# A change to a kernel

A Trainium2 kernel in raw Bass. Each change is traced through the code before it is run; then its result is given, and at the end why.

## The inputs

From the reference program:

~~~python
kernel_name = 'mk_dlrm_tower_d1_rec_r8_1a7abc'
~~~

The reference program's inputs, by name, type and shape:

~~~text
dense_ctx: float32 [512, 16]
ids: int32 [512, 39]
tbl_0: float32 [12500, 16]
tbl_1: float32 [12500, 16]
tbl_2: float32 [1250, 16]
tbl_3: float32 [1250, 16]
tbl_4: float32 [1000, 16]
tbl_5: float32 [1000, 16]
tbl_6: float32 [1250, 16]
tbl_7: float32 [125000, 16]
tbl_8: float32 [12500, 16]
tbl_9: float32 [1250, 16]
tbl_10: float32 [1250, 16]
tbl_11: float32 [1000, 16]
tbl_12: float32 [1250, 16]
tbl_13: float32 [1250, 16]
tbl_14: float32 [125000, 16]
tbl_15: float32 [1000, 16]
tbl_16: float32 [12500, 16]
tbl_17: float32 [1250, 16]
tbl_18: float32 [1250, 16]
tbl_19: float32 [125000, 16]
tbl_20: float32 [125000, 16]
tbl_21: float32 [1250, 16]
tbl_22: float32 [12500, 16]
tbl_23: float32 [12500, 16]
tbl_24: float32 [125000, 16]
tbl_25: float32 [12500, 16]
tbl_26: float32 [12500, 16]
tbl_27: float32 [12500, 16]
tbl_28: float32 [1250, 16]
tbl_29: float32 [125000, 16]
tbl_30: float32 [12500, 16]
tbl_31: float32 [125000, 16]
tbl_32: float32 [1000, 16]
tbl_33: float32 [1000, 16]
tbl_34: float32 [125000, 16]
tbl_35: float32 [1250, 16]
tbl_36: float32 [125000, 16]
tbl_37: float32 [125000, 16]
tbl_38: float32 [12500, 16]
W_top1: float32 [400, 512]
b_top1: float32 [512]
W_top2: float32 [512, 256]
b_top2: float32 [256]
W_top3: float32 [256, 1]
L0_rec_W0: float32 [128, 1521]
L0_rec_b0: float32 [128]
L0_rec_W1: float32 [128, 4992]
L0_rec_b1: float32 [128]
L0_rec_W2: float32 [128, 4992]
L0_rec_b2: float32 [128]
~~~

## The kernel

This version passes the check below.

~~~python
from contextlib import ExitStack
import numpy as np
import concourse.bass as bass
from concourse import mybir
F32 = mybir.dt.float32
F32R = mybir.dt.float32r
I32 = mybir.dt.int32
U32 = mybir.dt.uint32
ALU = mybir.AluOpType
ACT = mybir.ActivationFunctionType
AX = mybir.AxisListType
P = 128
B, F, D, H = 512, 39, 16, 128
FI, FO = 4, -(-F // 4)
FP = FI * FO
F1 = F + 1
CB = P // FI
COLS = CB * D
CHUNKS = B // CB
GB = P // D
GROUPS = CB // GB
R0 = F + 1
K0 = 3 * R0
T0 = (F // 2 + 1 + 2) // 3
SEGMENTS = 4
FT = P // D
HID1, HID2, DENSE = 512, 256, 16
XT = 4
W1_PARTS = 3
C_MASK = 0
C_ID = C_MASK + GB
C_ALL = C_ID + P
JB = 4
OWNERS = "ADADAADADA"
BLOCKS = len(OWNERS)
HALF = BLOCKS // 2
NA, ND = OWNERS.count("A"), OWNERS.count("D")
NA0, ND0 = OWNERS[:HALF].count("A"), OWNERS[:HALF].count("D")
YA, YD = 4, 2
assert NA * GROUPS % YA == 0 and ND * GROUPS % YD == 0 and JB * BLOCKS >= F > JB * (BLOCKS - 1)
CHAINS = 2
STEPS = JB * ND
S_HALF = JB * NA0
S_CHAIN = F - STEPS
S_SUM = S_CHAIN + CHAINS
SLOTS = S_SUM + 1
L0_TILES, L0_PRODS = 4, 2
L0_AFTER = ((0, 3), (0, 8), (1, 3), (1, 8), (2, 3), (2, 8), (3, 1))
L0_AFTER_0 = ((1, 3), (1, 6), (1, 9), (2, 2), (2, 5), (2, 8), (3, 1))
G_AFTER, TURN_1 = 6, (0, 8)
DIAG_AFTER = {0: 0, 2: 1, 4: 2, 6: 3}
def lay_after(prev):
    return (0, 1) if prev else (2, 1)
def turn_after(prev):
    return (2, 1) if prev else (3, 1)
def segments(i):
    ends = [F - 3 * i + F * u for u in range(SEGMENTS - 1)]
    return [((3 * i + a) % F, a, b) for a, b in zip([0] + ends, ends + [K0])]
def fields_of(q):
    return range(JB * q, min(JB * q + JB, F))
def slot_of(q):
    return JB * OWNERS[:q].count("A")
def uses_before(i, ring, x):
    if i >= ring:
        return T0 * x + i - ring + 1
    return 0 if isinstance(x, int) and x == 0 else T0 * (x - 1) + range(i, T0, ring)[-1] + 1
def wait_done(engine, semaphore, count):
    if not (isinstance(count, int) and count <= 0):
        engine.wait_ge(semaphore, count)
def build(nc, a):
    ctx = ExitStack()
    with ctx:
        def sb(name, shape, dt=F32):
            return ctx.enter_context(nc.sbuf_tensor(name, shape, dt))
        def ps(name, shape=(P, 512), dt=F32):
            return ctx.enter_context(nc.psum_tensor(name, list(shape), dt))
        def sem(name):
            return ctx.enter_context(nc.semaphore(name))
        const = sb("const", [P, C_ALL])
        rows = sb("rows", [P, CHUNKS, FO], I32)
        first_row = sb("first_row", [P, FO], I32)
        emb = sb("emb", [P, 2, FO * D])
        xt = sb("xt", [P, 2, P])
        x0 = sb("x0", [F, COLS])
        x0t = sb("x0t", [P, XT, GROUPS * F1])
        w0 = sb("w0", [K0, T0, H])
        w1h = sb("w1h", [P, F * H], F32R)
        w1l = sb("w1l", [P, F * H], F32R)
        w2 = sb("w2", [P, F, H])
        x0a = sb("x0a", [K0, COLS])
        tiles = sb("tiles", [K0, L0_TILES, COLS])
        prod0 = sb("prod0", [K0, L0_PRODS, COLS])
        x1 = sb("x1", [P, COLS])
        x1h = sb("x1h", [P, COLS], F32R)
        x1l = sb("x1l", [P, COLS], F32R)
        prods = sb("prods", [P, H, SLOTS])
        b1 = sb("b1", [P, H])
        chain = sb("chain", [P, CHAINS, H])
        x2t = sb("x2t", [P, GROUPS, H])
        diag = sb("diag", [P, 2, GB, F1])
        gram = sb("gram", [P, F1, B])
        z = sb("z", [P, 2, B])
        wt3 = sb("wt3", [P, HID2 // P])
        bias = sb("bias", [P, 2])
        bias2d = sb("bias2d", [P, 1])
        bt1 = sb("bt1", [P, HID1 // P])
        bt2 = sb("bt2", [P, HID2 // P])
        y = sb("y", [1, B])
        w0ab = gram[0:K0, 0:4, :].rearrange("p j b -> p (j b)")[:, 0:2 * T0 * H].rearrange("p (i n) -> p i n", i=2)
        after = prods[:, :, :].rearrange("p h s -> p (h s)")
        assert SLOTS * H >= 2 * HID1 + HID1 // P * HID2
        wt1 = after[:, 0:2 * HID1].rearrange("p (i n) -> p i n", i=2)
        wt2 = after[:, 2 * HID1:2 * HID1 + HID1 // P * HID2].rearrange("p (i n) -> p i n", i=HID1 // P)
        wt1_0, wt1d, dense = x1[:, :], x0a[0:DENSE, :], tiles[0:DENSE, 0, :]
        h1, h2 = gram[:, 0:4, :], gram[:, 4:6, :]
        scratch = nc.dram_tensor("x0_rows", (CHUNKS, FP, COLS), F32, kind="Internal").ap()
        acc0, misc = ps("acc0"), ps("misc")
        ya = [ps(f"ya{i}") for i in range(YA)]
        yd = [ps(f"yd{i}") for i in range(YD)]
        ids_in, const_in, w0_in, w2_in = (sem(n) for n in ("ids_in", "const_in", "w0_in", "w2_in"))
        w1_in = [sem(f"w1_in{i}") for i in range(W1_PARTS)]
        bias_in, mlp0_in, mlp_in, out_done = sem("bias_in"), sem("mlp0_in"), sem("mlp_in"), sem("out_done")
        gathered = [sem(f"gathered{i}") for i in range(2)]
        tile_in = [sem(f"tile_in{i}") for i in range(L0_TILES)]
        bias2d_ready = sem("bias2d_ready")
        w0_ready = sem("w0_ready")
        w1h_ready, w1_split = sem("w1h_ready"), sem("w1_split")
        rows_ready = sem("rows_ready")
        ones_ready = sem("ones_ready")
        x0_in = sem("x0_in")
        lay_done, x0_ready = sem("lay_done"), sem("x0_ready")
        scratch_in = sem("scratch_in")
        x0a_in = sem("x0a_in")
        prod0_ready, l0_done = sem("prod0_ready"), sem("l0_done")
        x1_ready = sem("x1_ready")
        x1h_front, x1h_back = sem("x1h_front"), sem("x1h_back")
        x1_front, x1_back = sem("x1_front"), sem("x1_back")
        z_sums = sem("z_sums")
        ya_ready, yd_ready = sem("ya_ready"), sem("yd_ready")
        ya_used, yd_used = sem("ya_used"), sem("yd_used")
        sums_done = sem("sums_done")
        x0t_done, x0t_ready = sem("x0t_done"), sem("x0t_ready")
        diag_ready = sem("diag_ready")
        g_done, g_ready = sem("g_done"), sem("g_ready")
        tail_mm, tail_act = sem("tail_mm"), sem("tail_act")
        FRONT, BACK = slice(0, (GROUPS - 1) * P), slice((GROUPS - 1) * P, COLS)
        def chunk_rows(c):
            return scratch[bass.ds(c, 1), :, :].rearrange("c r n -> (c r) n")
        def turned(c):
            return x0t[:, bass.ds(c & (XT - 1), 1), :].rearrange("p c n -> p (c n)")
        w1_raw = w2[:, :, :].rearrange("p j h -> p (j h)")
        def w1_part(i):
            return slice(i * F // W1_PARTS * H, (i + 1) * F // W1_PARTS * H)
        def load_x0a(engine, x):
            for u in range(3):
                engine.dma_start(x0a[u * R0:(u + 1) * R0, :], chunk_rows(x)[0:R0, :]).then_inc(x0a_in, 16)
        def load_tile(engine, x, i):
            wait_done(engine, prod0_ready, uses_before(i, L0_TILES, x))
            for row, a, b in segments(i):
                engine.dma_start(tiles[a:b, i % L0_TILES, :],
                                 chunk_rows(x)[row:row + b - a, :]).then_inc(tile_in[i % L0_TILES], 16)
        def multiply0(engine, x, i):
            if i == 0:
                engine.wait_ge(x0a_in, 3 * 16 * (x + 1))
            slot = i % L0_TILES
            engine.wait_ge(tile_in[slot], 16 * SEGMENTS * (x * len(range(slot, T0, L0_TILES)) + i // L0_TILES + 1))
            wait_done(engine, l0_done, uses_before(i, L0_PRODS, x))
            engine.tensor_tensor(prod0[:, i % L0_PRODS, :], tiles[:, slot, :], x0a[:, :],
                                 ALU.mult).then_inc(prod0_ready, 1)
        hid, hid2 = (acc0, ya[0], ya[1], ya[2]), (yd[1], ya[3])
        block = ctx.enter_context(nc.Block())
        @block.sync
        def _(sp):
            def load_x0(x):
                sp.wait_ge(scratch_in, 2 * 16 * (x + 1))
                wait_done(sp, x0t_done, x)
                sp.dma_start(x0[:, :], chunk_rows(x)[0:F, :]).then_inc(x0_in, 16)
            def load_layer0(x, nxt):
                sp.wait_ge(scratch_in, 2 * 16 * (x + 1))
                wait_done(sp, prod0_ready, T0 * x)
                load_x0a(sp, x)
                for i in range(T0 - 1):
                    load_tile(sp, x, i)
                if nxt:
                    load_x0(x + 1)
                load_tile(sp, x, T0 - 1)
            sp.dma_start(rows[:, :, :], a["ids"]).then_inc(ids_in, 16)
            sp.dma_start(first_row[:, :], a["first_row"]).then_inc(ids_in, 16)
            sp.dma_start(const[:, :], a["const"]).then_inc(const_in, 16)
            sp.dma_start(w0ab, a["w0ab"]).then_inc(w0_in, 16)
            for i, name in enumerate(("b0", "b2")):
                sp.dma_start(bias[:, i:i + 1], a[name].rearrange("(p o) -> p o", o=1)).then_inc(bias_in, 16)
            sp.dma_start(b1[:, :], a["b1"].rearrange("(o h) -> o h", o=1).to_broadcast([P, H])
                         ).then_inc(bias_in, 16)
            for i in range(W1_PARTS):
                sp.dma_start(w1_raw[:, w1_part(i)], a["w1"].rearrange("p j h -> p (j h)")[:, w1_part(i)]
                             ).then_inc(w1_in[i], 16)
            sp.wait_ge(scratch_in, 2 * 16)
            load_tile(sp, 0, 0)
            load_x0(0)
            load_tile(sp, 0, 2)
            for i in range(L0_TILES, T0):
                load_tile(sp, 0, i)
            load_x0(1)
            load_layer0(1, True)
            sp.wait_ge(w1_split, W1_PARTS)
            sp.dma_start(w2[:, :, :], a["w2"]).then_inc(w2_in, 16)
            for x in range(2, CHUNKS):
                load_layer0(x, x + 1 < CHUNKS)
            sp.dma_start(wt3[:, :], a["w_top3"]).then_inc(mlp_in, 16)
            sp.dma_start(bt1[:, :], a["b_top1"]).then_inc(mlp_in, 16)
            sp.dma_start(bt2[:, :], a["b_top2"]).then_inc(mlp_in, 16)
            sp.wait_ge(prod0_ready, T0 * CHUNKS)
            sp.dma_start(wt1d, a["W_top1"][3 * H:, :]).then_inc(mlp0_in, 16)
            sp.dma_start(dense, a["dense_t"]).then_inc(mlp0_in, 16)
            sp.wait_ge(x1_back, CHUNKS)
            sp.wait_ge(z_sums, CHUNKS)
            sp.dma_start(wt1_0, a["W_top1"][0:H, :]).then_inc(mlp0_in, 16)
            sp.wait_ge(sums_done, 2 * GROUPS * CHUNKS)
            sp.dma_start(wt1, a["W_top1"][H:3 * H, :].rearrange("(i p) n -> p i n", p=P)).then_inc(mlp_in, 16)
            sp.dma_start(wt2, a["W_top2"].rearrange("(i p) n -> p i n", p=P)).then_inc(mlp_in, 16)
            sp.wait_ge(tail_act, 8)
            sp.dma_start(a["out"].rearrange("b o -> o b"), y[:, :]).then_inc(out_done, 16)
            sp.wait_ge(out_done, 16)
        @block.gpsimd
        def _(pool):
            def gather(c, fo_range):
                wait_done(pool, lay_done, c - 1)
                for fo in fo_range:
                    pool.indirect_dma_start(
                        emb[:, c % 2, fo * D:(fo + 1) * D], None, a["tables"],
                        bass.IndirectOffsetOnAxis(ap=rows[:, c, fo:fo + 1].bitcast(U32), axis=0),
                    ).then_inc(gathered[c % 2], 16)
            def block_diagonal(c, g):
                n = GROUPS * c + g
                pool.wait_ge(x0t_ready, c + 1)
                wait_done(pool, g_done, n - 1)
                row = x0t[:, c % XT, g * F1:(g + 1) * F1].rearrange("p (o j) -> p o j", o=1)
                mask = const[:, C_MASK:C_MASK + GB].rearrange("p (b o) -> p b o", o=1)
                pool.tensor_tensor(diag[:, n % 2, :, :], row.to_broadcast([P, GB, F1]),
                                   mask.to_broadcast([P, GB, F1]), ALU.mult).then_inc(diag_ready, 1)
            pool.wait_ge(ids_in, 2 * 16)
            base = first_row[:, :].rearrange("p (o f) -> p o f", o=1).to_broadcast([P, CHUNKS, FO])
            pool.tensor_tensor(rows[:, :, :], rows[:, :, :], base, ALU.add).then_inc(rows_ready, 1)
            pool.wait_ge(rows_ready, 1)
            gather(0, range(FO))
            gather(1, range(1))
            pool.memset(x0t[:, :, :].rearrange("p c (g j) -> p (c g) j", j=F1)[:, :, F:F1], 1.0).then_inc(ones_ready, 1)
            pool.wait_ge(const_in, 16)
            pool.wait_ge(ones_ready, 1)
            gather(1, range(1, FO))
            gather(2, range(FO))
            for c in range(CHUNKS):
                for i in range(T0):
                    if c + 1 < CHUNKS:
                        multiply0(pool, c + 1, i)
                    if i in DIAG_AFTER:
                        block_diagonal(c, DIAG_AFTER[i])
                    if c + 3 < CHUNKS and 2 * i < FO:
                        gather(c + 3, range(2 * i, 2 * i + 2))
        @block.tensor
        def _(pe):
            def lay_out(c):
                pe.wait_ge(gathered[c % 2], 16 * FO * (c // 2 + 1))
                pe.transpose(misc[:, 0:P], emb[:, c % 2, 0:P], const[:, C_ID:C_ID + P])
                pe.transpose(misc[0:FO * D - P, P:2 * P], emb[:, c % 2, P:FO * D], const[:, C_ID:C_ID + P]
                             ).then_inc(lay_done, 1)
            def turn_x0(c):
                pe.wait_ge(x0_in, 16 * (c + 1))
                by_group = x0[:, :].rearrange("p (n g) -> p g n", g=GROUPS)
                for g in range(GROUPS):
                    mm = pe.transpose(misc[:, g * F:(g + 1) * F], by_group[:, g, :], const[0:F, C_ID:C_ID + F])
                mm.then_inc(x0t_done, 1)
            def layer0(x, i):
                pe.wait_ge(prod0_ready, T0 * x + i + 1)
                if i == 0:
                    wait_done(pe, x1_ready, x)
                pe.matmul(acc0[:, :], w0[:, i, :], prod0[:, i % L0_PRODS, :],
                          start=(i == 0), stop=(i == T0 - 1)).then_inc(l0_done, 1)
            def gram_group(n, g):
                pe.wait_ge(sums_done, 2 * n + 2)
                pe.wait_ge(diag_ready, n + 1)
                wait_done(pe, g_ready, n)
                pe.matmul(misc[:, 0:GB * F1], x2t[:, g, :],
                          diag[:, g % 2, :, :].rearrange("p b j -> p (b j)"),
                          start=True, stop=True).then_inc(g_done, 1)
            def layer1_block(n, g, q):
                k = OWNERS[:q].count(OWNERS[q])
                if OWNERS[q] == "A":
                    out, ready = ya[(NA * g + k) % YA], ya_ready
                    wait_done(pe, ya_used, NA * n + k - YA + 1)
                else:
                    out, ready = yd[(ND * g + k) % YD], yd_ready
                    wait_done(pe, yd_used, JB * (ND * n + k - YD + 1))
                fields = fields_of(q)
                cols = slice(fields[0] * H, (fields[-1] + 1) * H)
                xs, out = slice(g * P, (g + 1) * P), out[:, 0:len(fields) * H]
                pe.matmul(out, x1h[:, xs], w1h[:, cols], start=True, stop=False)
                pe.matmul(out, x1h[:, xs], w1l[:, cols], start=False, stop=False)
                pe.matmul(out, x1l[:, xs], w1h[:, cols], start=False, stop=True).then_inc(ready, 1)
            def chunk(c, prev, nxt, lay):
                l0_after = L0_AFTER if prev else L0_AFTER_0
                for g in range(GROUPS):
                    if g == 0:
                        pe.wait_ge(x1_front, c + 1)
                    if g == GROUPS - 1:
                        pe.wait_ge(x1_back, c + 1)
                    for q in range(BLOCKS):
                        layer1_block(GROUPS * c + g, g, q)
                        if nxt and (g, q) in l0_after:
                            layer0(c + 1, l0_after.index((g, q)))
                        if not prev and (g, q) == TURN_1:
                            pe.wait_ge(x0_ready, 2)
                            turn_x0(1)
                        if lay and (g, q) == lay_after(prev):
                            pe.wait_ge(x0t_ready, c + 2)
                            wait_done(pe, g_ready, GROUPS * c + g - 1)
                            lay_out(c + 2)
                        if lay and (g, q) == turn_after(prev):
                            pe.wait_ge(x0_ready, c + 3)
                            wait_done(pe, g_ready, GROUPS * c + g - 1)
                            turn_x0(c + 2)
                        if q == G_AFTER and (g or prev):
                            if not prev and g == 1:
                                pe.wait_ge(x0t_ready, 2)
                            if lay and g == lay_after(prev)[0]:
                                pe.wait_ge(x0_ready, c + 3)
                            if lay and g == turn_after(prev)[0]:
                                pe.wait_ge(x0t_ready, c + 3)
                            gram_group(GROUPS * c + g - 1, (g - 1) % GROUPS)
            pe.wait_ge(const_in, 16)
            lay_out(0)
            pe.wait_ge(x0_ready, 1)
            turn_x0(0)
            pe.wait_ge(w0_ready, 1)
            for i in range(T0):
                layer0(0, i)
            pe.wait_ge(x0t_ready, 1)
            lay_out(1)
            pe.wait_ge(w1_split, W1_PARTS)
            chunk(0, False, True, True)
            for c in range(1, CHUNKS - 2):
                chunk(c, True, True, True)
            chunk(CHUNKS - 2, True, True, False)
            chunk(CHUNKS - 1, True, False, False)
            def hidden1_early(m):
                cols = slice(m * P, (m + 1) * P)
                pe.matmul(hid[m][:, :], wt1_0[:, cols], z[:, 0, :], start=True, stop=False)
                pe.matmul(hid[m][:, :], wt1d[:, cols], dense, start=False, stop=False)
            pe.wait_ge(mlp0_in, 3 * 16)
            pe.wait_ge(z_sums, CHUNKS)
            hidden1_early(0)
            pe.wait_ge(ya_used, NA * GROUPS * CHUNKS - 2)
            hidden1_early(1)
            pe.wait_ge(ya_used, NA * GROUPS * CHUNKS)
            hidden1_early(2)
            hidden1_early(3)
            gram_group(GROUPS * CHUNKS - 1, GROUPS - 1)
            l2 = yd[0]
            pe.wait_ge(w2_in, 16)
            pe.wait_ge(g_ready, GROUPS * CHUNKS)
            for j in range(F):
                mm = pe.matmul(l2[:, :], w2[:, j, :], gram[:, j, :], start=(j == 0), stop=(j == F - 1))
            mm.then_inc(tail_mm, 1)
            pe.wait_ge(mlp_in, 5 * 16)
            for m, out in enumerate(hid):
                pe.matmul(out[:, :], wt1[:, 0, m * P:(m + 1) * P], gram[:, F, :], start=False, stop=False)
            pe.wait_ge(tail_act, 1)
            for m, out in enumerate(hid):
                pe.matmul(out[:, :], wt1[:, 1, m * P:(m + 1) * P], z[:, 1, :],
                          start=False, stop=True).then_inc(tail_mm, 1)
            for i in range(HID1 // P):
                pe.wait_ge(tail_act, 2 + i)
                for m, out in enumerate(hid2):
                    mm = pe.matmul(out[:, :], wt2[:, i, m * P:(m + 1) * P], h1[:, i, :],
                                   start=(i == 0), stop=(i == HID1 // P - 1))
                    if i == HID1 // P - 1:
                        mm.then_inc(tail_mm, 1)
            for i in range(HID2 // P):
                pe.wait_ge(tail_act, 6 + i)
                mm = pe.matmul(l2[0:1, :], wt3[:, i:i + 1], h2[:, i, :],
                               start=(i == 0), stop=(i == HID2 // P - 1))
            mm.then_inc(tail_mm, 1)
        @block.vector
        def _(dve):
            def multiply_add(c, g, q):
                n, k = GROUPS * c + g, OWNERS[:q].count("D")
                dve.wait_ge(yd_ready, ND * n + k + 1)
                for i, j in enumerate(fields_of(q)):
                    step = JB * k + i
                    wait_done(dve, yd_used, STEPS * n + step - CHAINS + 1)
                    product = yd[(ND * g + k) % YD][:, i * H:(i + 1) * H]
                    x = turned(c)[:, g * F1 + j:g * F1 + j + 1]
                    run = chain[:, step % CHAINS, :]
                    if step == STEPS - CHAINS:
                        wait_done(dve, sums_done, 2 * n)
                    out = run if step < STEPS - CHAINS else prods[:, :, S_CHAIN + step % CHAINS]
                    if step == 1:
                        dve.tensor_scalar(out, product, x, None, ALU.mult).then_inc(yd_used, 1)
                    else:
                        dve.scalar_tensor_tensor(out, product, x, run if step else b1[:, :],
                                                 ALU.mult, ALU.add).then_inc(yd_used, 1)
            def sum_half(c, g, half):
                n = GROUPS * c + g
                dve.wait_ge(ya_used, NA * n + (NA if half else NA0))
                if half:
                    dve.wait_ge(yd_used, STEPS * (n + 1))
                    dve.wait_ge(sums_done, 2 * n + 1)
                    wait_done(dve, g_done, n - GROUPS + 1)
                    src, out = prods[:, :, S_HALF:SLOTS], x2t[:, g, :]
                else:
                    wait_done(dve, sums_done, 2 * n)
                    src, out = prods[:, :, 0:S_HALF], prods[:, :, S_SUM]
                dve.tensor_reduce(out, src, AX.X, ALU.add).then_inc(sums_done, 1)
            def split_x1(c, cols, high, done):
                dve.wait_ge(high, c + 1)
                dve.tensor_tensor(x1l[:, cols], x1[:, cols], x1h[:, cols].bitcast(F32),
                                  ALU.subtract).then_inc(done, 1)
            def sum_dims(c):
                dve.tensor_reduce(z[:, 0, bass.ds(c * CB, CB)].rearrange("p (g b) -> p g b", g=GROUPS),
                                  x1[:, :].rearrange("p (g d b) -> p g b d", g=GROUPS, d=D), AX.X,
                                  ALU.add).then_inc(z_sums, 1)
            def chunk(c, prev, nxt):
                for g in range(GROUPS):
                    for half in range(2):
                        own = [q for q in range(half * HALF, (half + 1) * HALF) if OWNERS[q] == "D"]
                        for q in own:
                            multiply_add(c, g, q)
                            if q != own[0]:
                                continue
                            if nxt and (g, half) == (GROUPS - 1, 1):
                                split_x1(c + 1, FRONT, x1h_front, x1_front)
                            if (g, half) == (0, 0):
                                split_x1(c, BACK, x1h_back, x1_back)
                            if half:
                                sum_half(c, g, 0)
                            elif g:
                                sum_half(c, g - 1, 1)
                            elif prev:
                                sum_half(c - 1, GROUPS - 1, 1)
                            if (g, half) == (1, 0):
                                sum_dims(c)
            dve.wait_ge(w0_in, 16)
            dve.tensor_tensor(w0[:, :, :].rearrange("p s h -> p (s h)"), w0ab[:, 0], w0ab[:, 1],
                              ALU.add).then_inc(w0_ready, 1)
            dve.wait_ge(lay_done, 1)
            for i in range(W1_PARTS):
                dve.wait_ge(w1h_ready, i + 1)
                dve.tensor_tensor(w1l[:, w1_part(i)], w1_raw[:, w1_part(i)], w1h[:, w1_part(i)].bitcast(F32),
                                  ALU.subtract).then_inc(w1_split, 1)
            for i in range(T0):
                multiply0(dve, 0, i)
            dve.wait_ge(bias_in, 3 * 16)
            split_x1(0, FRONT, x1h_front, x1_front)
            chunk(0, False, True)
            with dve.Fori(1, CHUNKS - 1) as c:
                chunk(c, True, True)
            chunk(CHUNKS - 1, True, False)
            sum_half(CHUNKS - 1, GROUPS - 1, 1)
        @block.scalar
        def _(act):
            def evacuate_layout(c):
                act.wait_ge(lay_done, c + 1)
                wait_done(act, scratch_in, 2 * 16 * c)
                act.activation(xt[:, 0, :], misc[:, 0:P], ACT.Copy)
                act.activation(xt[0:FO * D - P, 1, :], misc[0:FO * D - P, P:2 * P], ACT.Copy).then_inc(x0_ready, 1)
                act.wait_ge(x0_ready, c + 1)
                by_row = chunk_rows(c).rearrange("(f o) n -> f (o n)", f=FI)
                for i, cols in enumerate((slice(0, FT * COLS), slice(FT * COLS, FO * COLS))):
                    act.dma_start(by_row[:, cols].rearrange("f (p b) -> p f b", b=CB),
                                  xt[0:(cols.stop - cols.start) // CB, i, :].rearrange("p (f b) -> p f b", f=FI),
                                  ).then_inc(scratch_in, 16)
            def evacuate_x0t(c):
                act.wait_ge(x0t_done, c + 1)
                act.activation(turned(c).rearrange("p (g j) -> p g j", j=F1)[:, :, 0:F],
                               misc[:, 0:GROUPS * F].rearrange("p (g j) -> p g j", j=F),
                               ACT.Copy).then_inc(x0t_ready, 1)
            def evacuate_x1(c):
                act.wait_ge(l0_done, T0 * (c + 1))
                wait_done(act, z_sums, c)
                act.activation(x1[:, :].rearrange("p (g n) -> p g n", g=GROUPS),
                               acc0[:, :].rearrange("p (n g) -> p g n", g=GROUPS), ACT.Identity, bias=bias[:, 0:1]).then_inc(x1_ready, 1)
                act.wait_ge(x1_ready, c + 1)
                act.activation(x1h[:, FRONT], x1[:, FRONT], ACT.Copy).then_inc(x1h_front, 1)
            def split_back(c):
                wait_done(act, ya_ready, NA * GROUPS * c)
                act.activation(x1h[:, BACK], x1[:, BACK], ACT.Copy).then_inc(x1h_back, 1)
            def evacuate_gram(n):
                act.wait_ge(g_done, n + 1)
                act.activation(gram[:, :, bass.ds(n * GB, GB)],
                               misc[:, 0:GB * F1].rearrange("p (b j) -> p j b", b=GB),
                               ACT.Copy).then_inc(g_ready, 1)
            def multiply(c, g, q):
                n, k = GROUPS * c + g, OWNERS[:q].count("A")
                act.wait_ge(ya_ready, NA * n + k + 1)
                if k in (0, NA0):
                    wait_done(act, sums_done, 2 * n + (1 if k else 0) - 1)
                for i, j in enumerate(fields_of(q)):
                    mm = act.activation(prods[:, :, slot_of(q) + i], ya[(NA * g + k) % YA][:, i * H:(i + 1) * H], ACT.Copy,
                                        scale=turned(c)[:, g * F1 + j:g * F1 + j + 1])
                mm.then_inc(ya_used, 1)
            def chunk(c, prev, nxt, lay):
                split_back(c)
                for g in range(GROUPS):
                    for q in range(BLOCKS):
                        if OWNERS[q] == "A":
                            multiply(c, g, q)
                        if lay and (g, q - 2) == lay_after(prev):
                            evacuate_layout(c + 2)
                        if lay and (g, q - 2) == turn_after(prev):
                            evacuate_x0t(c + 2)
                        if not prev and (g, q) == (TURN_1[0], TURN_1[1] + 1):
                            evacuate_x0t(1)
                        if q == G_AFTER + 1 and (g or prev):
                            evacuate_gram(GROUPS * c + g - 1)
                        if nxt and (g, q) == (L0_AFTER[-1][0], L0_AFTER[-1][1] - 1):
                            evacuate_x1(c + 1)
            act.wait_ge(bias_in, 3 * 16)
            act.mul(bias2d[:, :], bias[:, 1:2], float(D)).then_inc(bias2d_ready, 1)
            for i in range(W1_PARTS):
                act.wait_ge(w1_in[i], 16)
                act.activation(w1h[:, w1_part(i)], w1_raw[:, w1_part(i)], ACT.Copy).then_inc(w1h_ready, 1)
            evacuate_layout(0)
            act.wait_ge(scratch_in, 2 * 16)
            load_x0a(act, 0)
            for i in range(1, L0_TILES, 2):
                load_tile(act, 0, i)
            evacuate_x0t(0)
            evacuate_x1(0)
            evacuate_layout(1)
            chunk(0, False, True, True)
            with act.Fori(1, CHUNKS - 2) as c:
                chunk(c, True, True, True)
            chunk(CHUNKS - 2, True, True, False)
            chunk(CHUNKS - 1, True, False, False)
            evacuate_gram(GROUPS * CHUNKS - 1)
            act.wait_ge(tail_mm, 1)
            act.wait_ge(bias2d_ready, 1)
            act.activation(z[:, 1, :], yd[0][:, :], ACT.Identity, bias=bias2d[:, 0:1]).then_inc(tail_act, 1)
            act.wait_ge(mlp_in, 5 * 16)
            for m, src in enumerate(hid):
                act.wait_ge(tail_mm, 2 + m)
                act.activation(h1[:, m, :], src[:, :], ACT.Relu, bias=bt1[:, m:m + 1]).then_inc(tail_act, 1)
            for m, src in enumerate(hid2):
                act.wait_ge(tail_mm, 6 + m)
                act.activation(h2[:, m, :], src[:, :], ACT.Relu, bias=bt2[:, m:m + 1]).then_inc(tail_act, 1)
            act.wait_ge(tail_mm, 8)
            act.activation(y[:, :], yd[0][0:1, :], ACT.Copy).then_inc(tail_act, 1)
def constants():
    pack = np.zeros((P, C_ALL), np.float32)
    for row in range(P):
        pack[row, C_MASK + row % GB] = 1.0
        pack[row, C_ID + row] = 1.0
    return pack
def layer0_layout(w):
    w = w.reshape(H, F, F)
    pair = np.zeros((K0, 2, T0, H), np.float32)
    i = np.arange(F)
    for tile in range(T0):
        for u in range(3):
            shift = 3 * tile + u
            if shift > F // 2:
                continue
            pair[R0 * u:R0 * u + F, 0, tile] = w[:, i, (i + shift) % F].T
            if shift:
                pair[R0 * u:R0 * u + F, 1, tile] = w[:, (i + shift) % F, i].T
    return pair.reshape(K0, 2, T0 * H)
def kernel(**inputs):
    import concourse.bacc as bacc
    from concourse.bass_utils import run_bass_kernel_spmd
    def host(name):
        return np.ascontiguousarray(np.asarray(inputs[name]))
    tables = [host(f"tbl_{f}") for f in range(F)]
    starts = np.cumsum([0] + [len(t) for t in tables])
    field = np.minimum(np.arange(FP), F - 1).reshape(FI, FO).T
    arrays = {
        "tables": np.concatenate(tables),
        "ids": host("ids").reshape(CHUNKS, GROUPS, GB, F).transpose(0, 2, 1, 3).reshape(CHUNKS, CB, F)[:, :, field].transpose(3, 1, 0, 2).reshape(P, CHUNKS, FO),
        "first_row": np.repeat(starts[field.T].astype(np.int32), CB, axis=0),
        "const": constants(),
        "w0ab": layer0_layout(host("L0_rec_W0")),
        "w1": host("L0_rec_W1").reshape(H, F, H).transpose(2, 1, 0),
        "w2": host("L0_rec_W2").reshape(H, F, H).transpose(2, 1, 0),
        "b0": host("L0_rec_b0"), "b1": host("L0_rec_b1"), "b2": host("L0_rec_b2"),
        "W_top1": host("W_top1"), "W_top2": host("W_top2"),
        "dense_t": host("dense_ctx").T,
        "w_top3": host("W_top3").reshape(HID2 // P, P).T,
        "b_top1": host("b_top1").reshape(HID1 // P, P).T,
        "b_top2": host("b_top2").reshape(HID2 // P, P).T,
    }
    nc = bacc.Bacc("TRN2", target_bir_lowering=False, num_devices=1)
    aps = {}
    for name in arrays:
        arrays[name] = np.ascontiguousarray(arrays[name])
        aps[name] = nc.dram_tensor(f"in_{name}", arrays[name].shape, mybir.dt.from_np(arrays[name].dtype),
                                   kind="ExternalInput").ap()
    aps["out"] = nc.dram_tensor("out_y", (B, 1), F32, kind="ExternalOutput").ap()
    build(nc, aps)
    r = run_bass_kernel_spmd(nc, [{f"in_{n}": v for n, v in arrays.items()}], core_ids=[0])
    return r.results[0]["out_y"]
~~~

## The check

Each version is built for the chip and then run in the instruction-level simulator with its race detector on. The run must end, and the outputs must be finite and agree with the reference within bounds. A version can fail by a data race, a semaphore race, a deadlock, NaN or inf, wrong values, a read of memory that it has not written, or a refusal by the build. The simulator fills memory that was never written with NaN and refuses most reads of bytes that still belong to an earlier tile.

## Change 1, to the kernel above

~~~diff
--- before.py
+++ after.py
@@ -22,7 +22,9 @@
 R0 = F + 1
 K0 = 3 * R0
 T0 = (F // 2 + 1 + 2) // 3
-SEGMENTS = 4
+STORE = F + 3 * FO
+WRITES = 4
+WARM = 28
 FT = P // D
 HID1, HID2, DENSE = 512, 256, 16
 XT = 4
@@ -53,9 +55,6 @@
     return (0, 1) if prev else (2, 1)
 def turn_after(prev):
     return (2, 1) if prev else (3, 1)
-def segments(i):
-    ends = [F - 3 * i + F * u for u in range(SEGMENTS - 1)]
-    return [((3 * i + a) % F, a, b) for a, b in zip([0] + ends, ends + [K0])]
 def fields_of(q):
     return range(JB * q, min(JB * q + JB, F))
 def slot_of(q):
@@ -113,7 +112,7 @@
         wt2 = after[:, 2 * HID1:2 * HID1 + HID1 // P * HID2].rearrange("p (i n) -> p i n", i=HID1 // P)
         wt1_0, wt1d, dense = x1[:, :], x0a[0:DENSE, :], tiles[0:DENSE, 0, :]
         h1, h2 = gram[:, 0:4, :], gram[:, 4:6, :]
-        scratch = nc.dram_tensor("x0_rows", (CHUNKS, FP, COLS), F32, kind="Internal").ap()
+        scratch = nc.dram_tensor("x0_rows", (CHUNKS, STORE, COLS), F32, kind="Internal").ap()
         acc0, misc = ps("acc0"), ps("misc")
         ya = [ps(f"ya{i}") for i in range(YA)]
         yd = [ps(f"yd{i}") for i in range(YD)]
@@ -151,19 +150,24 @@
         w1_raw = w2[:, :, :].rearrange("p j h -> p (j h)")
         def w1_part(i):
             return slice(i * F // W1_PARTS * H, (i + 1) * F // W1_PARTS * H)
+        def row_blocks(x, row, step):
+            return bass.AP(scratch.tensor, (x * STORE + row) * COLS, [[step * COLS, 3], [COLS, R0], [1, COLS]])
+        def store_rows(engine, c, first, parts):
+            rows_out = chunk_rows(c)[first:first + parts * FO, :].rearrange("(f o) n -> f (o n)", f=parts)
+            for i, cols in enumerate((slice(0, FT * COLS), slice(FT * COLS, FO * COLS))):
+                engine.dma_start(rows_out[:, cols].rearrange("f (p b) -> p f b", b=CB),
+                                 xt[0:(cols.stop - cols.start) // CB, i, 0:parts * CB].rearrange("p (f b) -> p f b", f=parts),
+                                 ).then_inc(scratch_in, 16)
         def load_x0a(engine, x):
-            for u in range(3):
-                engine.dma_start(x0a[u * R0:(u + 1) * R0, :], chunk_rows(x)[0:R0, :]).then_inc(x0a_in, 16)
+            engine.dma_start(x0a[:, :], row_blocks(x, 0, 0)).then_inc(x0a_in, 16)
         def load_tile(engine, x, i):
             wait_done(engine, prod0_ready, uses_before(i, L0_TILES, x))
-            for row, a, b in segments(i):
-                engine.dma_start(tiles[a:b, i % L0_TILES, :],
-                                 chunk_rows(x)[row:row + b - a, :]).then_inc(tile_in[i % L0_TILES], 16)
+            engine.dma_start(tiles[:, i % L0_TILES, :], row_blocks(x, 3 * i, 1)).then_inc(tile_in[i % L0_TILES], 16)
         def multiply0(engine, x, i):
             if i == 0:
-                engine.wait_ge(x0a_in, 3 * 16 * (x + 1))
+                engine.wait_ge(x0a_in, 16 * (x + 1))
             slot = i % L0_TILES
-            engine.wait_ge(tile_in[slot], 16 * SEGMENTS * (x * len(range(slot, T0, L0_TILES)) + i // L0_TILES + 1))
+            engine.wait_ge(tile_in[slot], 16 * (x * len(range(slot, T0, L0_TILES)) + i // L0_TILES + 1))
             wait_done(engine, l0_done, uses_before(i, L0_PRODS, x))
             engine.tensor_tensor(prod0[:, i % L0_PRODS, :], tiles[:, slot, :], x0a[:, :],
                                  ALU.mult).then_inc(prod0_ready, 1)
@@ -172,16 +176,20 @@
         @block.sync
         def _(sp):
             def load_x0(x):
-                sp.wait_ge(scratch_in, 2 * 16 * (x + 1))
+                sp.wait_ge(scratch_in, WRITES * 16 * (x + 1))
                 wait_done(sp, x0t_done, x)
                 sp.dma_start(x0[:, :], chunk_rows(x)[0:F, :]).then_inc(x0_in, 16)
+            def store_again(c):
+                sp.wait_ge(x0_ready, c + 1)
+                store_rows(sp, c, F, 3)
             def load_layer0(x, nxt):
-                sp.wait_ge(scratch_in, 2 * 16 * (x + 1))
+                sp.wait_ge(scratch_in, WRITES * 16 * (x + 1))
                 wait_done(sp, prod0_ready, T0 * x)
                 load_x0a(sp, x)
                 for i in range(T0 - 1):
                     load_tile(sp, x, i)
                 if nxt:
+                    store_again(x + 1)
                     load_x0(x + 1)
                 load_tile(sp, x, T0 - 1)
             sp.dma_start(rows[:, :, :], a["ids"]).then_inc(ids_in, 16)
@@ -195,13 +203,14 @@
             for i in range(W1_PARTS):
                 sp.dma_start(w1_raw[:, w1_part(i)], a["w1"].rearrange("p j h -> p (j h)")[:, w1_part(i)]
                              ).then_inc(w1_in[i], 16)
-            sp.wait_ge(scratch_in, 2 * 16)
-            load_tile(sp, 0, 0)
+            store_again(0)
             load_x0(0)
-            load_tile(sp, 0, 2)
+            load_tile(sp, 0, 1)
+            load_tile(sp, 0, 3)
+            store_again(1)
+            load_x0(1)
             for i in range(L0_TILES, T0):
                 load_tile(sp, 0, i)
-            load_x0(1)
             load_layer0(1, True)
             sp.wait_ge(w1_split, W1_PARTS)
             sp.dma_start(w2[:, :, :], a["w2"]).then_inc(w2_in, 16)
@@ -330,6 +339,8 @@
                             gram_group(GROUPS * c + g - 1, (g - 1) % GROUPS)
             pe.wait_ge(const_in, 16)
             lay_out(0)
+            for _ in range(WARM):
+                pe.matmul(acc0[:, 0:P], const[:, C_ID:C_ID + P], const[:, C_ID:C_ID + P], start=True, stop=True)
             pe.wait_ge(x0_ready, 1)
             turn_x0(0)
             pe.wait_ge(w0_ready, 1)
@@ -461,15 +472,11 @@
         def _(act):
             def evacuate_layout(c):
                 act.wait_ge(lay_done, c + 1)
-                wait_done(act, scratch_in, 2 * 16 * c)
+                wait_done(act, scratch_in, WRITES * 16 * c)
                 act.activation(xt[:, 0, :], misc[:, 0:P], ACT.Copy)
                 act.activation(xt[0:FO * D - P, 1, :], misc[0:FO * D - P, P:2 * P], ACT.Copy).then_inc(x0_ready, 1)
                 act.wait_ge(x0_ready, c + 1)
-                by_row = chunk_rows(c).rearrange("(f o) n -> f (o n)", f=FI)
-                for i, cols in enumerate((slice(0, FT * COLS), slice(FT * COLS, FO * COLS))):
-                    act.dma_start(by_row[:, cols].rearrange("f (p b) -> p f b", b=CB),
-                                  xt[0:(cols.stop - cols.start) // CB, i, :].rearrange("p (f b) -> p f b", f=FI),
-                                  ).then_inc(scratch_in, 16)
+                store_rows(act, c, 0, FI)
             def evacuate_x0t(c):
                 act.wait_ge(x0t_done, c + 1)
                 act.activation(turned(c).rearrange("p (g j) -> p g j", j=F1)[:, :, 0:F],
@@ -521,9 +528,9 @@
                 act.wait_ge(w1_in[i], 16)
                 act.activation(w1h[:, w1_part(i)], w1_raw[:, w1_part(i)], ACT.Copy).then_inc(w1h_ready, 1)
             evacuate_layout(0)
-            act.wait_ge(scratch_in, 2 * 16)
+            act.wait_ge(scratch_in, WRITES * 16)
             load_x0a(act, 0)
-            for i in range(1, L0_TILES, 2):
+            for i in range(0, L0_TILES, 2):
                 load_tile(act, 0, i)
             evacuate_x0t(0)
             evacuate_x1(0)
@@ -572,7 +579,7 @@
         return np.ascontiguousarray(np.asarray(inputs[name]))
     tables = [host(f"tbl_{f}") for f in range(F)]
     starts = np.cumsum([0] + [len(t) for t in tables])
-    field = np.minimum(np.arange(FP), F - 1).reshape(FI, FO).T
+    field = (np.arange(FP) % F).reshape(FI, FO).T
     arrays = {
         "tables": np.concatenate(tables),
         "ids": host("ids").reshape(CHUNKS, GROUPS, GB, F).transpose(0, 2, 1, 3).reshape(CHUNKS, CB, F)[:, :, field].transpose(3, 1, 0, 2).reshape(P, CHUNKS, FO),
~~~

### Trace

1. The hunks in order:
   - Constants: `SEGMENTS` goes; `STORE = F + 3 * FO`, `WRITES = 4` and `WARM = 28` come.
   - `segments` goes.
   - `scratch` changes from 40 to `STORE` rows per chunk.
   - `row_blocks` and `store_rows` are new. `load_x0a` and `load_tile` become one DMA each, and `multiply0` gets new counts on `x0a_in` and `tile_in`.
   - SP: `load_x0` and `load_layer0` wait for `WRITES * 16`; `store_again` is new.
   - SP start: order is now store 0, x0 0, tiles 1 and 3, store 1, x0 1, tiles 4 to 6.
   - PE: 28 matmuls into `acc0`.
   - ACT: `evacuate_layout` uses `store_rows` and the new count. The start loads tiles 0 and 2.
   - Host: `field` becomes modulo F.

2. Sizes. F=39, FO=10, FI=4, R0=40, K0=120, COLS=512, CHUNKS=16, GROUPS=4. T0=(19+1+2)//3=7. STORE=69.

3. Do the wide reads stay inside written rows? For tile i, block u starts at row 3*i+u and covers 40 rows. The last trip, i=6, u=2, reads rows 20 to 59. ACT stores rows 0 to 39 and SP stores 39 to 68, so all are written. `row_blocks(x, 0, 0)` repeats rows 0 to 39 three times, and a source may repeat. The pattern holds 3*40*512=61440 elements, equal to 120*512 in the destination. The shapes differ ([3,40,512] against [120,512]); whether the builder insists on equal shapes is not shown.

4. Are the values right? Row r should hold field r mod 39. The first store puts slot f*10+o at that row, and slot 39 now carries field 0. The second puts parts 0 to 2, fields 0 to 29, at rows 39 to 68, and row 39+k holds field k. Block row 39 of each u meets a zero weight row, since `pair` fills only `R0 * u:R0 * u + F`. Tile values agree with the old segments on the weighted rows.

5. Do the stores overlap? ACT's second DMA writes f=3, o=9, which is row 39. SP's first DMA writes f=0, o=0 of `chunk_rows(c)[39:69]`, also row 39. Both queues wait only for `x0_ready` at c+1; no wait orders one after the other, and the Trainium skill's DMA page says nothing orders DMAs across engines. The bytes are equal (field 0 twice), so the values survive, but it is an unordered pair of writes in DRAM. This stands as a possible race, depending on whether equal writes to DRAM are reported.

6. Can `scratch_in` be met by a mix? For chunk c there are two ACT and two SP DMAs, 64 in all. `store_again(c)` needs `x0_ready` >= c+1, which ACT raises only after `wait_done(act, scratch_in, 64*c)`. So no increment of chunk c comes before the previous 64 are complete: chunk 0 waits for 64, chunk 1 for 128, chunk 15 for 1024. Each wait is for a full phase. The same wait guards the overwrite of `xt`, which SP now reads too.

7. Tile semaphores. Slot 0 serves i=0 and 4; slots 1 and 2 serve 1,5 and 2,6; slot 3 serves 3. Slot 0 in chunk 0 needs 16 then 32; in chunk 1, 48. One DMA each matches. Reload of slot 0 with tile 4 waits for `prod0_ready` >= 1, which also implies that the first load was awaited.

8. Warm matmuls: `const` is awaited by `const_in`; the output is `acc0[:, 0:P]`, read by nobody before `layer0(0,0)` with `start=True` on the same engine. `misc`, which ACT reads meanwhile, is another bank. Clean.

9. Start-up order. Question: SP now has a wait on `x0_ready` in front of tiles 4 to 6; who raises it to 2? SP runs `store_again(0)` (needs 1), `load_x0(0)` (needs `scratch_in` 64), `load_tile(sp, 0, 1)`, `load_tile(sp, 0, 3)`, then `store_again(1)`: `sp.wait_ge(x0_ready, c + 1)`, value 2.
   - The only increment of `x0_ready` is in `evacuate_layout`. The second comes from `evacuate_layout(1)`.
   - ACT's stream is `evacuate_layout(0)`, wait 64, `load_x0a(act, 0)`, tiles 0 and 2, `evacuate_x0t(0)`, `evacuate_x1(0)`, `evacuate_layout(1)`.
   - `evacuate_x1(0)` begins with `act.wait_ge(l0_done, T0 * (c + 1))`, which is 7.

10. What does `l0_done` = 7 need? PE runs `layer0(0, i)` for i=0..6, each waiting for `prod0_ready` >= i+1. For i=4 it needs 5, from `multiply0(dve, 0, 4)`, which waits for `tile_in[0]` >= 16*(0+1+1)=32. ACT's tile 0 gives 16. The other 16 comes from `load_tile(sp, 0, 4)`, which stands after `store_again(1)` on SP. ACT loads only tiles 0 and 2, so no other queue supplies it.

11. The cycle: SP at `x0_ready` >= 2; ACT at `l0_done` >= 7, stuck at 4; PE at `prod0_ready` >= 5, stuck at 4; DVE at `tile_in[0]` >= 32, stuck at 16; back to SP. PE closes a second path: `lay_out(1)` stands behind its `layer0` loop, so `lay_done` stays 1. GpSimd cannot help, as it does not load chunk 0 tiles, and its first `multiply0`, for chunk 1, waits for `x0a_in` >= 32, whose load stands in `load_layer0(1)` behind `store_again(1)`. In the old order `load_x0(1)` came after the tile loop, so no such wait preceded tiles 4 to 6.

12. Steady state, for the remainder: in `load_layer0(x)`, `store_again(x+1)` needs `x0_ready` x+2, raised in ACT's chunk x-1 for x>=2. ACT's `evacuate_layout(x+2)` comes in chunk x, after that store can go. No cycle there, but the program never reaches it.

13. Ranking. The hang at start-up is certain on every schedule. The doubled row 39 in chunk 0 is earlier in time, but its report depends on treatment of identical DRAM writes. The forecast is that the run stops with the queues waiting on each other around SP's `store_again(1)`, with a reported data race on `scratch` as the rival.

Verdict before the run: it deadlocks (chance of passing: 3 in 100).

### Result

The version failed with a data race.

~~~text
RaceCondition: Single-core race (core 0)
WRITE(x0_rows) without proper synchronization with prior op WRITE(x0_rows) that updates scratch_in to 16, but this WRITE only waited on scratch_in >= 0. Both are SDMA packets (numbered per (queue, engine) ring, over the whole run, in the order their producers registered them): prior is packets on HWDGE queue of SP (qSPDynamicHW) engines 0,1,2,3,4,5,6,7,8,9,10,11,12,13,14,15 (#10 on engine 0); current is packets on HWDGE queue of Activation (qActDynamicHW) engines 0,1,2,3,4,5,6,7,8,9,10,11,12,13,14,15 (#1 on engine 0): different DMA queues, and nothing but a waited semaphore orders packets acro [cut]
Prior Instruction I-63 :  SP DMACopy wait:S[x0_ready]>=1 out=[dt.float32@x0_rows_set+19968:[[32, 128], [5120, 3], [1, 32]]] in=[dt.float32@xt_set:[[256, 128], [32, 3], [1, 32]]] queue=qSPDynamicHW mode=Copy oob_is_err=True cce_op=AluOpType.bypass single_packet=False ant_dge_precooked=True  update:S[scratch_in]+=16
Current Instruction I-6155 : ACT DMACopy out=[dt.float32@x0_rows_set+4096:[[32, 32], [5120, 4], [1, 32]]] in=[dt.float32@xt_set+128:[[256, 32], [32, 4], [1, 32]]] queue=qActDynamicHW mode=Copy oob_is_err=True cce_op=AluOpType.bypass single_packet=False ant_dge_precooked=True  update:S[scratch_in]+=16
~~~

## Trying a fix

Step 5: offset 19968 is row 39, where SP's I-63 starts; ACT's I-6155 starts at 4096, row 8, and ends on row 39 at f=3. SP must wait for both ACT stores, 64*c + 32. Steps 9 to 11 also require `store_again(1)` after tiles 4 to 6.

~~~diff
--- before.py
+++ after.py
@@ -182,4 +182,5 @@
             def store_again(c):
                 sp.wait_ge(x0_ready, c + 1)
+                sp.wait_ge(scratch_in, WRITES * 16 * c + 2 * 16)
                 store_rows(sp, c, F, 3)
             def load_layer0(x, nxt):
@@ -208,8 +209,8 @@
             load_tile(sp, 0, 1)
             load_tile(sp, 0, 3)
+            for i in range(L0_TILES, T0):
+                load_tile(sp, 0, i)
             store_again(1)
             load_x0(1)
-            for i in range(L0_TILES, T0):
-                load_tile(sp, 0, i)
             load_layer0(1, True)
             sp.wait_ge(w1_split, W1_PARTS)
~~~

Only ACT's pair can raise `scratch_in` from 64*c to 64*c + 32, because SP's pair follows the wait; readers still need all 64. Tiles 4 to 6 no longer wait behind chunk 1's layout, so `l0_done` reaches 7 and ACT reaches `evacuate_layout(1)`. The new wait could close another cycle, but ACT issues its pair right after raising `x0_ready`. A fault hidden by the early stop, such as one in the wide loads, remains possible. Chance of passing: 87 in 100.

The patched version passed the check.

The run confirms that no race or deadlock is left in the simulator; the patched version was not run on a chip. The added wait cures the race but orders more than needed: only ACT's second store and SP's first share a row, yet both SP stores now follow both ACT stores, which gives up the overlap of the two queues. The reordering of `store_again(1)` was not tested alone, so the run does not prove it necessary.

## Why change 1 failed

The rule comes from the message: only a waited semaphore orders DMAs on different queues. The Trainium skill's DMA page agrees. Before the change no row was stored twice: ACT alone stored rows 0 to 39 of a chunk, and its two DMAs covered different rows.

On a chip this pair should do no harm (not run): `np.arange(FP) % F` makes slot 39 field 0, so both writes carry equal bytes, and the readers wait for all four stores. The start-up cycle is a separate fault that would hang a chip.

The trace in hindsight. Step 13 went wrong. Step 5 had found the exact pair but treated it as "a possible race, depending on whether equal writes to DRAM are reported". The check lists a data race without exempting equal values, and the stores have no wait between them. Step 13 admitted that this pair comes earlier, yet ranked the hang above it as "certain on every schedule". The race was just as certain: both stores of chunk 0 are issued once `x0_ready` reaches 1, before the cycle at `store_again(1)` can close.

Steps 9 to 11 recount correctly. The message stopped the run before that hang could show, so no run has shown it. The patched version does not have it: tiles 4 to 6 are loaded before `store_again(1)`.

To carry over. When several DMAs write one buffer, on one queue or on several, compute the rows that each DMA writes. An overlap with nothing that orders one write after the other is a race for this checker even with equal bytes, and it outranks a hang that forms later.
